# A change to a kernel

A Trainium2 kernel in Tile for eight cores. Each change is traced through the code before it is run; then its result is given, and at the end why.

## The inputs

From the reference program:

~~~python
kernel_name = 'mk_decoder_preln_d1_seqx_r4_d85932'
~~~

The reference program's inputs, by name, type and shape, before any split over the cores:

~~~text
x: bfloat16 [4, 512, 256]
ctx_1024: bfloat16 [4, 64, 256]
L0_attn_query_proj: bfloat16 [16, 16, 256]
L0_attn_key_proj: bfloat16 [16, 16, 256]
L0_attn_value_proj: bfloat16 [16, 64, 256]
L0_attn_output_proj: bfloat16 [256, 16, 64]
L0_xattn_fm_w: bfloat16 [16, 16]
L0_xattn_fm_b: bfloat16 [16]
L0_xattn_fc_w: bfloat16 [256, 512]
L0_xattn_fc_b: bfloat16 [256]
L0_ffn_W_r: bfloat16 [256, 256]
L0_ffn_W_k: bfloat16 [256, 256]
L0_ffn_W_v: bfloat16 [256, 256]
L0_ffn_mu_r: bfloat16 [256]
L0_ffn_mu_k: bfloat16 [256]
~~~

## The kernel

This version passes the check below.

~~~python
import ml_dtypes
import numpy as np
import concourse.bass as bass
from concourse import mybir
from concourse.libnrt import (
    PhysicalAddress,
    get_dma_mask_from_physical,
    logical_to_physical_core_id,
)
F = mybir.ActivationFunctionType
A = mybir.AluOpType
X = mybir.AxisListType.X
BF = mybir.dt.bfloat16
F32 = mybir.dt.float32
HF = mybir.dt.float16
POOL = mybir.EngineType.Pool
B_WO, B_FC, B_WV, B_RK, NB = 0, 8, 12, 14, 22
def input_shard_spec():
    ab = ("core_a", "core_b")
    every = ("core_a", "core_b", "hbm")
    return {
        "x": (ab, None, None),
        "ctx_1024": (ab, None, None),
        "L0_attn_query_proj": (None, "hbm", None),
        "L0_attn_key_proj": ("hbm", None, None),
        "L0_attn_value_proj": ("hbm", None, None),
        "L0_attn_output_proj": (every, None, None),
        "L0_xattn_fc_w": (every, None),
        "L0_ffn_W_r": (every, None),
        "L0_ffn_W_k": (every, None),
        "L0_ffn_W_v": (every, None),
    }
def _peer(arm, rank):
    lg = arm.logical - arm.logical % 8 + rank
    phys = logical_to_physical_core_id(lg % 128, arm.node_id_4, trn_type="TRN2")
    return PhysicalAddress.from_phys(phys), get_dma_mask_from_physical(arm.pa.phys, phys)
def _consts():
    c = np.zeros((128, 128 + 128 + 8 + 4 + 1), np.float32)
    i = np.arange(128)
    c[i, i] = 1.0
    c[:, 128:256] = i[:, None] // 16 == i[None, :] // 16
    c[:, 256:264] = i[:, None] // 16 == np.arange(8)[None, :]
    c[:, 264:268] = ((i[:, None] // 16) % 4 == np.arange(4)[None, :]) / 16.0
    c[:, 268] = np.where(i < 64, 1.0, -1.0)
    sel = np.zeros((16, 1024), np.float32)
    for h in range(16):
        sel[h, 64 * h : 64 * h + 64] = -1.0
    return c.astype(ml_dtypes.bfloat16), sel.astype(ml_dtypes.bfloat16), np.eye(128, dtype=np.float16)
def kernel(tc, ins, outs):
    nc = tc.nc
    out = outs[0]
    cst_np, sel_np, idh_np = _consts()
    cst_d = nc.inline_tensor(cst_np, name="cst_tab")
    sel_d = nc.inline_tensor(sel_np, name="sel_tab")
    idh_d = nc.inline_tensor(idh_np, name="idh_tab")
    ALL = [list(range(8))]
    with (
        tc.sbuf_pool(name="w", bufs=1) as wp,
        tc.sbuf_pool(name="wk", bufs=2) as kp,
        tc.psum_pool(name="px", bufs=1) as px,
        tc.manual_schedule(),
    ):
        def T(shape, dt, name):
            return wp.tile(shape, dt, name=name)
        xn = T([128, 4, 256], BF, "xn")
        cst = T([128, 269], BF, "cst")
        idh_t = T([128, 128], HF, "idh")
        sel = T([16, 1024], BF, "sel")
        wqk = T([128, 2, 256], BF, "wqk")
        wv = T([128, 4, 256], BF, "wv")
        wn = T([32, NB * 128], HF, "wn")
        wrk = T([32, 2, 256], HF, "wrk")
        mub = T([32, 2, 256], HF, "mub")
        fmw = T([16, 16], BF, "fmw")
        fmb_c = T([16, 1], BF, "fmb_c")
        fmb_r = T([1, 16], BF, "fmb_r")
        fcb = T([1, 256], BF, "fcb")
        ctx2 = T([128, 256], BF, "ctx2")
        xw = T([128, 2, 256], BF, "xw")
        g = T([128, 8, 2, 256], BF, "g")
        win = [T([128, 2, 256], HF, f"win{i}") for i in range(4)]
        all_w = T([128, 8, NB * 32], HF, "all_w")
        mine = T([128, NB * 32], HF, "mine")
        hrecv = T([128, 2], HF, "hrecv")
        hsend = T([128, 2], HF, "hsend")
        eps = T([128, 1], F32, "eps")
        ones = T([1, 128], BF, "ones")
        dum = T([128, 1], F32, "dum")
        zer = T([128, 512], BF, "zer")
        xr = ins["x"][0].rearrange("(t p) d -> p t d", p=128)
        nc.sync.dma_start(out=xn[:, 0:2, :], in_=xr[:, 0:2, :])
        nc.scalar.dma_start(out=xn[:, 2:4, :], in_=xr[:, 2:4, :])
        nc.sync.dma_start(out=cst[:], in_=cst_d[:, :])
        nc.scalar.dma_start(out=wqk[:, 1, :], in_=ins["L0_attn_key_proj"].rearrange("h k d -> (h k) d"))
        nc.sync.dma_start(out=wqk[:, 0, :], in_=ins["L0_attn_query_proj"].rearrange("k h d -> h k d"))
        nc.sync.dma_start(out=idh_t[:], in_=idh_d[:, :])
        nc.sync.dma_start(
            out=wv[:],
            in_=ins["L0_attn_value_proj"].rearrange("h v d -> (h v) d").rearrange("(t p) d -> p t d", p=128),
        )
        nc.gpsimd.dma_start(out=wn[:, 0:1024], in_=ins["L0_attn_output_proj"].rearrange("d h v -> d (h v)"))
        nc.gpsimd.dma_start(out=wn[:, 1024:1536], in_=ins["L0_xattn_fc_w"][:, :])
        nc.gpsimd.dma_start(out=wrk[:, 0, :], in_=ins["L0_ffn_W_r"][:, :])
        nc.gpsimd.dma_start(out=wrk[:, 1, :], in_=ins["L0_ffn_W_k"][:, :])
        nc.gpsimd.dma_start(
            out=mub[:, 0, :], in_=ins["L0_ffn_mu_r"].rearrange("(o p) -> o p", o=1).broadcast_to([32, 256])
        )
        nc.gpsimd.dma_start(
            out=mub[:, 1, :], in_=ins["L0_ffn_mu_k"].rearrange("(o p) -> o p", o=1).broadcast_to([32, 256])
        )
        nc.gpsimd.dma_start(out=wn[:, 1536:1792], in_=ins["L0_ffn_W_v"][:, :])
        nc.sync.dma_start(out=ctx2[0:64, :], in_=ins["ctx_1024"][0])
        nc.sync.dma_start(out=ctx2[64:128, :], in_=ins["ctx_1024"][0])
        nc.sync.dma_start(out=fmw[:], in_=ins["L0_xattn_fm_w"][:, :])
        nc.sync.dma_start(out=fmb_c[:], in_=ins["L0_xattn_fm_b"].rearrange("(p o) -> p o", o=1))
        nc.sync.dma_start(out=fmb_r[:], in_=ins["L0_xattn_fm_b"].rearrange("(o p) -> o p", o=1))
        nc.sync.dma_start(out=fcb[:], in_=ins["L0_xattn_fc_b"].rearrange("(o p) -> o p", o=1))
        nc.sync.dma_start(out=sel[:], in_=sel_d[:, :])
        pid = nc.sync.partition_id()
        half = pid & 1
        nc.sync.dma_start(out=xw[:], in_=ins["x"][0, bass.ds(half * 256, 256), :].rearrange("(t p) d -> p t d", p=128))
        ident = cst[:, 0:128]
        idh = idh_t[:]
        bmask = cst[:, 128:256]
        mk4 = cst[:, 264:268]
        nc.vector.memset(zer[:].bitcast(F32), 0.0)
        nc.vector.memset(eps[:], 1e-5)
        neg1 = T([128, 4], F32, "neg1")
        nc.vector.memset(neg1[:], -1.0)
        nc.scalar.activation(dum[:], eps[:], F.Abs_reciprocal_sqrt)
        nc.vector.memset(hrecv[:], 0.0)
        nc.vector.memset(ones[:], 1.0)
        vs = T([128, 8, 4, 2, 64], HF, "vs")
        for hi in range(2):
            nc.vector.memset(vs[:, hi::2, :, 1 - hi, :].bitcast(F32), 0.0)
        VB = T([128, 8, 2, 33], BF, "VB")
        cc_cm = tc.collective(
            replica_groups=ALL,
            shared_outs=[g[:], hrecv[:], all_w[:]] + [w_[:] for w_ in win],
            sems=8,
        )
        cc = cc_cm.__enter__()
        ps_cm = tc.psum_pool(name="ps", bufs=1)
        pp = ps_cm.__enter__()
        def S(shape=(128, 2, 512), dt=F32, name="s"):
            return pp.tile(list(shape), dt, name=name, tag="s", bufs=3)
        def O(shape=(128, 512), dt=F32, name="o"):
            return px.tile(list(shape), dt, name=name, tag="o", bufs=1)
        def PX(shape=(128, 512), dt=F32, name="o"):
            return px.tile(list(shape), dt, name=name, tag="x", bufs=1)
        def warm(n, dst, cols=512):
            for _ in range(n):
                nc.tensor.matmul(dst, zer[:, 0:128], zer[:, 0:cols])
        wt = PX(name="wt")
        warm(7, wt[:])
        mv = T([128, 4, 2], F32, "mv")
        rs = T([128, 4], F32, "rs")
        xh = T([128, 4, 256], HF, "xh")
        bn = T([128, 4, 6], F32, "bn")
        wqkT = T([128, 2, 2, 128], HF, "wqkT")
        wvT = T([128, 2, 512], HF, "wvT")
        xT = T([128, 2, 512], HF, "xT")
        def stats(t):
            nc.vector.bn_stats(bn[:, t, :], xn[:, t, :])
        def aggr(t):
            nc.vector.bn_aggr(mv[:, t, :], bn[:, t, :])
            nc.scalar.activation(rs[:, t : t + 1], mv[:, t, 1:2], F.Abs_reciprocal_sqrt, bias=eps[:])
        tpx = [S((128, 2, 256), HF, f"tpx{i}") for i in range(2)]
        def apply(t):
            nc.vector.tensor_scalar(
                xh[:, t, :], xn[:, t, :], mv[:, t, 0:1], rs[:, t : t + 1], op0=A.subtract, op1=A.mult
            )
        def tr_h(t):
            for b in range(2):
                nc.tensor.transpose(
                    tpx[t // 2][:, b, 128 * (t % 2) : 128 * (t % 2) + 128], xh[:, t, 128 * b : 128 * b + 128], idh
                )
        tpw = O((128, 2, 2, 128), BF, "tpw")
        for i in (1, 0):
            for b in range(2):
                nc.tensor.transpose(tpw[:, i, b, :], wqk[:, i, 128 * b : 128 * b + 128], ident)
        stats(0)
        stats(1)
        aggr(0)
        stats(2)
        aggr(1)
        stats(3)
        apply(0)
        tr_h(0)
        warm(1, wt[:])
        aggr(2)
        apply(1)
        tr_h(1)
        aggr(3)
        nc.scalar.copy(wqkT[:], tpw[:])
        nc.scalar.activation(dum[:], rs[:, 3:4], F.Exp, scale=-1.0)
        apply(2)
        tr_h(2)
        apply(3)
        def hmask(h, n=512):
            return cst[:, 256 + h : 257 + h].broadcast_to([128, n])
        qT = T([128, 512], HF, "qT")
        kT = T([128, 512], HF, "kT")
        kM = [T([128, 512], HF, f"kM{i}") for i in range(8)]
        pq_ = PX(name="pq_")
        pk_ = [O((128, 256), F32, "pk0"), S((128, 256), F32, "pk1")]
        tpv = S((128, 2, 512), BF, "tpv")
        def proj(i, dst, hf):
            for b in range(2):
                nc.tensor.matmul(
                    dst, wqkT[:, i, b, :], xT[:, b, 256 * hf : 256 * hf + 256], start=b == 0, stop=b == 1
                )
        tr_h(3)
        warm(1, wt[:])
        nc.vector.tensor_copy(xT[:, :, 0:256], tpx[0][:])
        nc.vector.tensor_copy(xT[:, :, 256:512], tpx[1][:])
        proj(1, pk_[0][:], 0)
        proj(0, pq_[:, 0:256], 0)
        proj(0, pq_[:, 256:512], 1)
        proj(1, pk_[1][:], 1)
        for b in range(2):
            for r in range(4):
                nc.tensor.transpose(tpv[:, b, 128 * r : 128 * r + 128], wv[:, r, 128 * b : 128 * b + 128], ident)
        nc.vector.tensor_tensor(kM[0][:, 0:256], pk_[0][:], hmask(0, 256), op=A.mult)
        nc.vector.tensor_scalar(qT[:], pq_[:], 0.25, None, op0=A.mult)
        nc.vector.tensor_tensor(kM[0][:, 256:512], pk_[1][:], hmask(0, 256), op=A.mult)
        nc.vector.tensor_copy(wvT[:, 0, :], tpv[:, 0, :])
        for i in range(2):
            nc.scalar.copy(kT[:, 256 * i : 256 * i + 256], pk_[i][:])
        nc.scalar.copy(wvT[:, 1, :], tpv[:, 1, :])
        def emit_kM(h, parts=1):
            n = 512 // parts
            for i in range(parts):
                nc.gpsimd.tensor_tensor(kM[h][:, n * i : n * i + n], kT[:, n * i : n * i + n], hmask(h, n), op=A.mult)
        vN = T([128, 4, 8, 64], HF, "vN")
        def emit_v(t):
            vv = (PX if t % 2 else O)(name="vv")
            if t == 1:
                warm(2, vv[:])
            for b in range(2):
                nc.tensor.matmul(
                    vv[:], xT[:, b, 128 * t : 128 * t + 128], wvT[:, b, :], start=b == 0, stop=b == 1
                )
            dst = vN[:, t].rearrange("p h v -> p (h v)")
            (nc.vector.tensor_copy if t < 2 else nc.scalar.copy)(dst, vv[:])
        def wsl(blk):
            return all_w[:, :, 32 * blk : 32 * blk + 32]
        WK = T([128, 2, 2, 256], HF, "WK")
        def emit_w_fold():
            wab = wn[:, B_RK * 128 :].rearrange("p (a i c) -> p a i c", a=2, i=2)
            nc.gpsimd.tensor_tensor(wab[:, 0], wrk[:], mub[:], op=A.mult)
            nc.gpsimd.tensor_tensor(wab[:, 1], wrk[:], wab[:, 0], op=A.subtract)
            wvb = wn[:, B_WV * 128 : B_RK * 128]
            nc.gpsimd.tensor_scalar(wvb, wvb, 0.5, None, op0=A.mult)
        tws = {}
        def emit_w_pack0():
            tws["w"] = PX((128, NB, 32), HF, "tw")
            for j in range(NB):
                nc.tensor.transpose(tws["w"][:, j, :], wn[:, 128 * j : 128 * j + 128], idh[0:32, 0:32])
        def emit_w_pack1():
            nc.scalar.copy(mine[:], tws["w"][:].rearrange("p a b -> p (a b)"))
            cc.remote_dma_broadcast_einops(all_w[:], mine[:], remote_sem=cc.sems[7], repeat="R p f -> S p R f")
        def emit_w_land():
            cc.wait_inc(cc.sems[7], 16, acquire=[all_w[:]])
            for ab in range(2):
                for c in range(2):
                    nc.gpsimd.tensor_copy(
                        WK[:, ab, c, :].rearrange("p (r j) -> p r j", r=8), wsl(B_RK + 4 * ab + 2 + c)
                    )
        B2 = T([128, 2, 2, 64], HF, "B2")
        bcol = T([128, 1], F32, "bcol")
        sgn = T([128, 1], F32, "sgn")
        KB = T([128, 4, 4, 64], BF, "KB")
        ctxT = T([128, 2, 128], HF, "ctxT")
        KT = T([128, 4, 64], BF, "KT")
        R16 = T([16, 8, 16], BF, "R16")
        FM = T([16, 8, 16], BF, "FM")
        br = T([1, 16, 16], BF, "br")
        def emit_ctx0():
            nc.gpsimd.tensor_copy(sgn[:], cst[:, 268:269])
            nc.gpsimd.memset(VB[:], 0.0)
            nc.gpsimd.memset(VB[0:64, :, 0, 32:33], 1.0)
            nc.gpsimd.memset(VB[64:128, :, 1, 32:33], 1.0)
            nc.gpsimd.tensor_copy(R16[:], ident[0:16, 0:16].unsqueeze(1).broadcast_to([16, 8, 16]))
            nc.gpsimd.tensor_copy(FM[:], fmw[:].unsqueeze(1).broadcast_to([16, 8, 16]))
            nc.gpsimd.tensor_copy(br[:], fmb_r[:].unsqueeze(1).broadcast_to([1, 16, 16]))
        def emit_ctx_t0():
            tws["c"] = PX((128, 2, 128), BF, "tw")
            for b in range(2):
                nc.tensor.transpose(tws["c"][:, b, :], ctx2[:, 128 * b : 128 * b + 128], ident)
        def emit_ctx_t1():
            nc.vector.tensor_copy(ctxT[:], tws["c"][:])
        def emit_ctx_b0():
            pc = tws["b"] = PX((128, 256), F32, "pc")
            r16 = R16[:].rearrange("p a b -> p (a b)")
            nc.tensor.matmul(pc[:, 0:128], FM[:].rearrange("p a b -> p (a b)"), r16)
            nc.tensor.matmul(pc[:, 128:129], r16, fmb_c[:])
        def emit_ctx_b1():
            pc = tws["b"]
            for s in range(2):
                nc.vector.scalar_tensor_tensor(
                    B2[:, :, s, :], pc[:, 0:128].rearrange("p (g e) -> p g e", g=2), 1.0 - 2 * s,
                    bmask.rearrange("p (g e) -> p g e", g=2), op0=A.mult, op1=A.mult,
                )
            nc.vector.tensor_tensor(bcol[:], pc[:, 128:129], sgn[:], op=A.mult)
        zs = T([128, 512], F32, "zs")
        def emit_ctx_z0():
            zc = tws["z"] = PX((128, 512), F32, "zc")
            for gq in range(4):
                nc.tensor.matmul(
                    zc[:, 256 + 64 * gq : 320 + 64 * gq], B2[:, gq % 2].rearrange("p s e -> p (s e)"),
                    ctxT[:, gq // 2, 0:64],
                )
            for b in range(2):
                zb = zc[:, 128 * b : 128 * b + 128]
                nc.tensor.matmul(zb, ones[:], br[:].rearrange("p a b -> p (a b)")[:, 0:128], start=True, stop=False)
                nc.tensor.matmul(
                    zb.rearrange("p (g e) -> p g e", g=2), ctxT[:, b, :], B2[:, :, 0, :], start=False, stop=True
                )
        def emit_ctx_z1():
            nc.vector.tensor_copy(zs[:], tws["z"][:])
        def emit_ctx_z2():
            zc = zs[:]
            nc.scalar.activation(KT[:].rearrange("p g k -> p (g k)"), zc[:, 256:512], F.Exp, bias=bcol[:])
            zv = zc[:, 0:256].rearrange("p (i h e) -> p i h e", i=8, h=2)
            for h in range(2):
                rows = slice(64 * h, 64 * h + 64)
                nc.scalar.activation(VB[rows, :, h, 0:16], zv[rows, :, h, :], F.Exp)
                nc.scalar.activation(VB[rows, :, h, 16:32], zv[rows, :, h, :], F.Exp, scale=-1.0)
        def emit_kb(gq):
            nc.gpsimd.tensor_tensor(
                KB[:, gq],
                KT[:, gq, :].unsqueeze(1).broadcast_to([128, 4, 64]),
                mk4.unsqueeze(2).broadcast_to([128, 4, 64]),
                op=A.mult,
            )
        sums = T([128, 8, 4], F32, "sums")
        rec = T([128, 8, 4], F32, "rec")
        nmx = T([128, 8, 4], F32, "nmx")
        E = [kp.tile([128, 4, 512], HF, name=f"E{i}", tag=f"E{i}", bufs=1) for i in range(3)]
        sc = {}
        def emit_S(gi):
            h, m2 = gi // 2, gi % 2
            sc[gi] = S(name="sc")
            for j in range(2):
                m = 2 * m2 + j
                nc.tensor.matmul(sc[gi][:, j, :], kM[h][:, 128 * m : 128 * m + 128], qT[:])
        def emit_max(gi):
            h, m2 = gi // 2, gi % 2
            nc.vector.tensor_reduce(nmx[:, h, 2 * m2 : 2 * m2 + 2], sc[gi][:], op=A.max, axis=X, negate=True)
        def emit_exp(gi):
            h, m2 = gi // 2, gi % 2
            for j in range(2):
                m = 2 * m2 + j
                nc.scalar.activation(
                    E[h % 3][:, m, :], sc[gi][:, j, :], F.Exp, bias=nmx[:, h, m : m + 1],
                    accum_out=sums[:, h, m : m + 1],
                )
        def emit_vs(h, eng, ms=slice(0, 4)):
            n = ms.stop - ms.start
            if h in (4, 5):
                nc.gpsimd.tensor_tensor(rec[:, h, ms], sums[:, h, ms], neg1[:], op=A.pow)
            else:
                nc.vector.reciprocal(rec[:, h, ms], sums[:, h, ms])
            eng.tensor_tensor(
                vs[:, h, ms, h % 2, :], vN[:, ms, h, :], rec[:, h, ms].unsqueeze(2).broadcast_to([128, n, 64]),
                op=A.mult,
            )
        po = [None]
        def emit_AV(h, ms=(0, 1, 2, 3), halves=(0, 1)):
            hi = h % 2
            if h < 6:
                if hi == 0:
                    po[0] = O(name="po")
                parts = [(po[0][:], slice(0, 512))]
            else:
                parts = []
                for i in halves:
                    if hi == 0 and ms[0] == 0:
                        po[0] = po[0] if i else {}
                        po[0][i] = S((128, 256), F32, "po")
                    parts.append((po[0][i][:], slice(256 * i, 256 * i + 256)))
            for m in ms:
                for p, sl in parts:
                    nc.tensor.matmul(
                        p, vs[:, h, m].rearrange("p a v -> p (a v)"), E[h % 3][:, m, sl],
                        start=hi == 0 and m == 0, stop=hi == 1 and m == 3,
                    )
        def emit_send(i):
            oT = kp.tile([128, 512], HF, name="oT")
            if i == 1:
                nc.scalar.copy(oT[:], po[0][:])
            elif i < 3:
                nc.vector.tensor_copy(oT[:], po[0][:])
            else:
                nc.vector.tensor_copy(oT[:, 0:256], po[0][0][:])
                nc.scalar.copy(oT[:, 256:512], po[0][1][:])
            for arm in tc.SwitchCoreId([POOL]):
                me = arm.logical % 8
                q = me % 2
                pa, mask = _peer(arm, me ^ 1)
                assert mask == 0xFFFF
                cc.remote_dma_fused(
                    [
                        bass.RemoteDMATransfer(
                            dma_engine_mask=mk,
                            src=oT[:, 256 * hf : 256 * hf + 256],
                            dst=bass.Dst(win[i][:, q, :], rid=to.rid, pnc=to.pnc, write_sem=cc.sems[i].sem),
                        )
                        for mk, hf, to in ((0x00FF, 1 - q, pa), (0xFF00, q, arm.pa))
                    ]
                )
        def emit_recv(i):
            cc.wait_inc(cc.sems[i], 16, acquire=[win[i][:]])
        emit_kM(1, 2)
        emit_kM(2)
        emit_w_fold()
        emit_kM(3)
        emit_S(0)
        emit_max(0)
        emit_S(1)
        emit_max(1)
        x1 = {}
        def emit_x1(t, pieces):
            if t not in x1:
                x1[t] = (PX if t == 1 else O)((128, 256), F32, f"x1{t}")
                nc.tensor.matmul(x1[t][:], ident, xw[:, t, :], start=True, stop=False, skip_group_check=True)
            for i in pieces:
                for q in range(2):
                    nc.tensor.matmul(
                        x1[t][:].rearrange("p (r j) -> p r j", r=8),
                        win[i][:, q, 128 * t : 128 * t + 128], wsl(B_WO + 4 * q + i),
                        start=False, stop=(i == 3 and q == 1), skip_group_check=True,
                    )
        for gi in range(16):
            h = gi // 2
            if gi + 2 < 16:
                emit_S(gi + 2)
            if gi == 13:
                emit_vs(6, nc.vector, slice(0, 2))
            elif gi == 14:
                emit_send(2)
                emit_vs(6, nc.vector, slice(2, 4))
            elif gi == 15:
                emit_vs(7, nc.vector, slice(0, 2))
            elif gi % 2 == 0 and h > 0:
                emit_vs(h - 1, nc.gpsimd)
                if 4 <= h + 3 < 8:
                    emit_kM(h + 3)
            if gi % 4 == 2 and 2 < gi < 14 and gi != 10:
                emit_send((gi - 6) // 4)
            emit_exp(gi)
            if gi == 10:
                emit_send(1)
            if gi == 0:
                emit_v(0)
                emit_v(1)
            if gi + 2 < 16:
                emit_max(gi + 2)
            if gi % 2 == 1 and 0 < h < 7:
                emit_AV(h - 1)
            if gi == 0:
                emit_v(2)
            elif gi == 1:
                emit_v(3)
            elif gi == 2:
                emit_w_pack0()
            elif gi == 3:
                emit_w_pack1()
                emit_ctx0()
            elif gi == 5:
                emit_ctx_t0()
            elif gi == 6:
                emit_ctx_t1()
            elif gi == 8:
                emit_ctx_b0()
            elif gi == 9:
                emit_ctx_b1()
            elif gi == 10:
                emit_ctx_z0()
            elif gi == 11:
                emit_ctx_z1()
            elif gi == 12:
                emit_w_land()
                emit_recv(0)
            elif gi == 13:
                emit_recv(1)
            elif gi == 14:
                emit_AV(6, (0, 1), (0,))
                emit_x1(1, (0, 1))
            elif gi == 15:
                emit_AV(6, (0, 1), (1,))
                emit_AV(6, (2, 3))
                emit_AV(7, (0, 1))
                emit_x1(0, (0, 1))
                emit_recv(2)
        emit_ctx_z2()
        emit_kb(0)
        emit_kb(1)
        emit_vs(7, nc.vector, slice(2, 4))
        emit_AV(7, (2, 3))
        emit_send(3)
        emit_kb(2)
        emit_kb(3)
        ps_cm.__exit__(None, None, None)
        pq_cm = tc.psum_pool(name="pq", bufs=1)
        pq = pq_cm.__enter__()
        def BG(shape, dt, name):
            return pq.tile(list(shape), dt, name=name, tag="b", bufs=4)
        def O2(shape, dt, name):
            return pq.tile(list(shape), dt, name=name, tag="o2", bufs=2)
        for t in (1, 0):
            emit_x1(t, (2,))
        nc.scalar.activation(dum[:], sums[:, 7, 3:4], F.Abs_reciprocal_sqrt)
        emit_recv(3)
        emit_x1(1, (3,))
        emit_x1(0, (3,))
        TT = (1, 0)
        mv_ = {t: T([128, 2], F32, f"mvp{t}") for t in TT}
        rs_ = {t: T([128, 1], F32, f"rsp{t}") for t in TT}
        bn_ = {t: T([128, 6], F32, f"bnp{t}") for t in TT}
        xq = {t: T([128, 256], HF, f"xq{t}") for t in TT}
        def ln_stats(t):
            nc.vector.bn_stats(bn_[t][:], x1[t][:])
            nc.vector.bn_aggr(mv_[t][:], bn_[t][:])
            nc.scalar.activation(rs_[t][:], mv_[t][:, 1:2], F.Abs_reciprocal_sqrt, bias=eps[:])
        def ln_apply(t):
            nc.vector.tensor_scalar(xq[t][:], x1[t][:], mv_[t][:, 0:1], rs_[t][:], op0=A.subtract, op1=A.mult)
        def tr_x(t):
            tq = O2((128, 2, 128), HF, "tq")
            for b in range(2):
                nc.tensor.transpose(tq[:, b, :], xq[t][:, 128 * b : 128 * b + 128], idh)
            return tq
        def fill(n):
            w_ = O2((128, 512), F32, "wt2")
            warm(n, w_[:])
        qTt, oTt = {}, {}
        UN = [(t, b) for t in TT for b in range(2)]
        wt2 = BG((128, 512), F32, "wt2")
        warm(5, wt2[:])
        for t in TT:
            ln_stats(t)
        for t in TT:
            ln_apply(t)
        nc.scalar.activation(dum[:], rs_[0][:], F.Exp, scale=-1.0)
        for t in TT:
            tq = tr_x(t)
            qTt[t] = kp.tile([128, 2, 128], HF, name="qTt")
            nc.vector.tensor_copy(qTt[t][:], tq[:])
        Q = {t: kp.tile([128, 4, 128], BF, name="Q") for t in TT}
        mx = {t: kp.tile([128, 16], BF, name="mx") for t in TT}
        mxT = {u_: kp.tile([8, 128], BF, name="mxT", bufs=4) for u_ in UN}
        ET = {t: kp.tile([128, 8, 128], BF, name="ET") for t in TT}
        ob = {t: kp.tile([128, 2, 8, 32], BF, name="ob") for t in TT}
        sn, st, u = {}, {}, {}
        def emit_Q(t, b):
            zq = O2((128, 2, 128), F32, "zq")
            for g2 in range(2):
                nc.tensor.matmul(zq[:, g2, :], B2[:, g2].rearrange("p s e -> p (s e)"), qTt[t][:, b, :])
            nc.scalar.activation(Q[t][:, 2 * b : 2 * b + 2, :], zq[:], F.Exp, bias=bcol[:])
        def emit_sn(t, b):
            sn[t, b] = BG((128, 2, 256), F32, "sn")
            for g2 in range(2):
                gq = 2 * b + g2
                nc.tensor.matmul(sn[t, b][:, g2, :], Q[t][:, gq, :], KB[:, gq].rearrange("p h k -> p (h k)"))
            nc.vector.tensor_reduce(
                mx[t][:, 8 * b : 8 * b + 8], sn[t, b][:].rearrange("p g (h k) -> p (g h) k", k=64), op=A.max, axis=X
            )
        def emit_tm(t, b, eng):
            tm = O2((8, 128), BF, "tm")
            nc.tensor.transpose(tm[:], mx[t][:, 8 * b : 8 * b + 8], ident)
            eng(mxT[t, b][:], tm[:])
        def emit_st_kb(t, b):
            st[t, b] = BG((128, 4, 128), F32, "st")
            for j in range(4):
                i = 4 * b + j
                c = 128 * (i % 2)
                nc.tensor.matmul(
                    st[t, b][:, j, :], KB[:, i // 2].rearrange("p h k -> p (h k)")[:, c : c + 128],
                    Q[t][:, i // 2, :], start=j == 0, stop=False, skip_group_check=True,
                )
        def emit_st_sel(t, b):
            for j in range(4):
                nc.tensor.matmul(
                    st[t, b][:, j, :], sel[0:8, 128 * j : 128 * j + 128], mxT[t, b][:], start=False, stop=True,
                    skip_group_check=True,
                )
            nc.scalar.activation(ET[t][:, 4 * b : 4 * b + 4, :], st[t, b][:], F.Exp)
        def emit_u(t, b):
            u[t, b] = BG((128, 4, 66), F32, "u")
            for j in range(4):
                i = 4 * b + j
                nc.tensor.matmul(
                    u[t, b][:, j, :], ET[t][:, i, :], VB[:, i].rearrange("p h f -> p (h f)"),
                    start=True, stop=True, skip_group_check=True,
                )
        def emit_ob(t, b):
            ru = kp.tile([128, 8], F32, name="ru")
            uv = u[t, b][:].rearrange("p j (h f) -> p (j h) f", f=33)
            nc.vector.reciprocal(ru[:], uv[:, :, 32])
            nc.vector.tensor_tensor(
                ob[t][:, b], uv[:, :, 0:32], ru[:].unsqueeze(2).broadcast_to([128, 8, 32]), op=A.mult
            )
        def emit_to(t, b, eng):
            obf = ob[t][:].rearrange("p b h f -> p (b h f)")
            if b == 0:
                oTt[t] = kp.tile([128, 4, 128], BF, name="oTt")
            to = O2((128, 2, 128), BF, "to")
            for c in range(2):
                nc.tensor.transpose(to[:, c, :], obf[:, 256 * b + 128 * c : 256 * b + 128 * c + 128], ident)
            eng(oTt[t][:, 2 * b : 2 * b + 2, :], to[:])
        def emit_fc(t, b):
            for c in (2 * b, 2 * b + 1):
                nc.tensor.matmul(
                    x1[t][:].rearrange("p (r j) -> p r j", r=8), oTt[t][:, c, :], wsl(B_FC + c),
                    start=False, stop=c == 3, skip_group_check=True,
                )
        emit_Q(1, 0)
        emit_Q(1, 1)
        emit_sn(1, 0)
        emit_Q(0, 0)
        emit_sn(1, 1)
        emit_Q(0, 1)
        emit_sn(0, 0)
        emit_sn(0, 1)
        for t in TT:
            nc.tensor.matmul(x1[t][:], ones[:], fcb[:], start=False, stop=False, skip_group_check=True)
        act, dve = nc.scalar.copy, nc.vector.tensor_copy
        emit_tm(1, 0, act)
        emit_st_kb(1, 0)
        emit_st_sel(1, 0)
        emit_tm(1, 1, dve)
        emit_st_kb(1, 1)
        emit_st_sel(1, 1)
        emit_tm(0, 0, dve)
        emit_st_kb(0, 0)
        emit_st_sel(0, 0)
        emit_tm(0, 1, dve)
        emit_u(1, 0)
        emit_st_kb(0, 1)
        emit_st_sel(0, 1)
        nc.scalar.activation(dum[:], ET[0][:, 7, 0:1], F.Abs_reciprocal_sqrt, bias=eps[:])
        emit_ob(1, 0)
        emit_u(1, 1)
        emit_to(1, 0, dve)
        emit_ob(1, 1)
        emit_u(0, 0)
        emit_fc(1, 0)
        emit_ob(0, 0)
        emit_to(1, 1, dve)
        emit_u(0, 1)
        emit_to(0, 0, dve)
        emit_ob(0, 1)
        emit_fc(1, 1)
        emit_to(0, 1, dve)
        ln_stats(1)
        emit_fc(0, 0)
        emit_fc(0, 1)
        xp = T([128, 2, 257], HF, "xp")
        y = T([128, 2, 256], BF, "y")
        kr_, ff, th_ = {}, {}, {}
        def emit_xp(t):
            tq = tr_x(t)
            if t == 1:
                nc.vector.tensor_copy(hsend[:], tq[:, :, 127])
            nc.vector.tensor_copy(xp[:, :, 1 + 128 * t : 129 + 128 * t], tq[:])
            if t == 1:
                for arm in tc.SwitchCoreId([POOL]):
                    me = arm.logical % 8
                    if me % 2 == 0:
                        pa, mask = _peer(arm, me ^ 1)
                        cc.remote_dma(
                            hrecv[:], hsend[:], remote_sem=cc.sems[4], pid=pa.pnc, routing_id=pa.rid,
                            dma_engine_mask=mask,
                        )
                    else:
                        cc.wait_inc(cc.sems[4], 16, acquire=[hrecv[:]])
        def emit_shift(t, ab):
            if ab == 0:
                ff[t] = [BG((128, 256), F32, "ff") for _ in range(2)]
            sl = slice(1 - ab + 128 * t, 129 - ab + 128 * t)
            for c in range(2):
                for d in range(2):
                    nc.tensor.matmul(
                        ff[t][0][:, 128 * d : 128 * d + 128], WK[:, ab, c, 128 * d : 128 * d + 128],
                        xp[:, c, sl], start=ab + c + d == 0, stop=ab == 1 and c == 1, skip_group_check=True,
                    )
            for c in range(2):
                nc.tensor.matmul(
                    ff[t][1][:].rearrange("p (r j) -> p r j", r=8), xp[:, c, sl],
                    wsl(B_RK + 4 * ab + c), start=ab + c == 0, stop=ab + c == 2,
                )
        def emit_ka(t):
            kr_[t] = kp.tile([128, 256], F32, name="kr")
            nc.scalar.activation(kr_[t][:], ff[t][0][:], F.Relu)
            ka = kp.tile([128, 2, 128], BF, name="ka")
            nc.scalar.activation(ka[:].rearrange("p d n -> p (d n)"), kr_[t][:], F.Square)
            kr_[t] = ka
        def emit_th(t):
            th_[t] = kp.tile([128, 256], F32, name="th")
            nc.scalar.activation(th_[t][:], ff[t][1][:], F.Tanh, scale=0.5)
        def emit_out(t):
            kv = O2((128, 256), F32, "kv")
            for d in range(2):
                nc.tensor.matmul(
                    kv[:].rearrange("p (r j) -> p r j", r=8), kr_[t][:, d, :], wsl(B_WV + d),
                    start=d == 0, stop=d == 1,
                )
            tmp = kp.tile([128, 256], F32, name="tmp")
            nc.vector.scalar_tensor_tensor(tmp[:], th_[t][:], 1.0, kv[:], op0=A.add, op1=A.mult)
            nc.vector.tensor_tensor(y[:, t, :], tmp[:], x1[t][:], op=A.add)
            for arm in tc.SwitchCoreId([POOL]):
                me = arm.logical % 8
                pa, mask = _peer(arm, 0)
                cc.remote_dma(
                    g[:, me, t, :], y[:, t, :], remote_sem=cc.sems[5 + t], pid=pa.pnc, routing_id=pa.rid,
                    dma_engine_mask=mask,
                )
        ln_apply(1)
        ln_stats(0)
        emit_xp(1)
        nc.scalar.activation(dum[:], rs_[0][:], F.Tanh)
        ln_apply(0)
        emit_shift(1, 0)
        emit_xp(0)
        emit_shift(1, 1)
        emit_ka(1)
        emit_th(1)
        emit_shift(0, 0)
        nc.vector.tensor_copy(xp[:, :, 0], hrecv[:])
        emit_out(1)
        emit_shift(0, 1)
        emit_ka(0)
        emit_th(0)
        emit_out(0)
        for t in TT:
            for arm in tc.SwitchCoreId([POOL, mybir.EngineType.SP]):
                me = arm.logical % 8
                if me == 0:
                    tot = 0
                    for r in range(8):
                        src, _ = _peer(arm, r)
                        tot += bin(get_dma_mask_from_physical(src.phys, arm.pa.phys)).count("1")
                    cc.wait_inc(cc.sems[5 + t], tot, acquire=[g[:, :, t, :]])
                    nc.sync.dma_start(
                        out=out.rearrange("b (h t p) d -> p (b h) t d", h=2, p=128)[:, :, t, :], in_=g[:, :, t, :]
                    )
        pq_cm.__exit__(None, None, None)
        cc_cm.__exit__(None, None, None)
~~~

## The check

Each version is built for the chip and then run in the instruction-level simulator with its race detector on. The run must end, and the outputs must be finite and agree with the reference within bounds. A version can fail by a data race, a semaphore race, a deadlock, NaN or inf, wrong values, a read of memory that it has not written, or a refusal by the build. The simulator fills memory that was never written with NaN and refuses most reads of bytes that still belong to an earlier tile. Tile gives a tile its slot at its first write; tiles of one tag take their slots in the order in which the code first writes them, while other ready work may be reordered; a deadlock over slots is found when the kernel is built. The race detector takes semaphore waits and drains, with what follows from them, as order. Queue order serves between TensorE's matmuls and transposes, except in the row-tile case below; on another engine it does not order a compute instruction's write after an earlier compute instruction's read, whatever the distance. It also counts as data races, when nothing orders them, two engines on one PSUM bank and 32-partition quadrant, reads included; two matmuls from different row tiles of one tiling mode into one bank and quadrant; and two Pool instructions in which different Q7 cores both read or both write the same 16 partitions, the cores being counted from each operand's start partition. A wait on an engine's compute instruction covers its earlier compute instructions. Most reads of SBUF or PSUM bytes last written under another tensor's name are refused, padding included.

## Change 1, to the kernel above

~~~diff
--- before.py
+++ after.py
@@ -202,8 +202,8 @@
         qT = T([128, 512], HF, "qT")
         kT = T([128, 512], HF, "kT")
         kM = [T([128, 512], HF, f"kM{i}") for i in range(8)]
-        pq_ = PX(name="pq_")
         pk_ = [O((128, 256), F32, "pk0"), S((128, 256), F32, "pk1")]
+        pq_ = [PX((128, 256), F32, "pq0"), S((128, 256), F32, "pq1")]
         tpv = S((128, 2, 512), BF, "tpv")
         def proj(i, dst, hf):
             for b in range(2):
@@ -215,14 +215,15 @@
         nc.vector.tensor_copy(xT[:, :, 0:256], tpx[0][:])
         nc.vector.tensor_copy(xT[:, :, 256:512], tpx[1][:])
         proj(1, pk_[0][:], 0)
-        proj(0, pq_[:, 0:256], 0)
-        proj(0, pq_[:, 256:512], 1)
+        proj(0, pq_[0][:], 0)
+        proj(0, pq_[1][:], 1)
         proj(1, pk_[1][:], 1)
         for b in range(2):
             for r in range(4):
                 nc.tensor.transpose(tpv[:, b, 128 * r : 128 * r + 128], wv[:, r, 128 * b : 128 * b + 128], ident)
         nc.vector.tensor_tensor(kM[0][:, 0:256], pk_[0][:], hmask(0, 256), op=A.mult)
-        nc.vector.tensor_scalar(qT[:], pq_[:], 0.25, None, op0=A.mult)
+        nc.vector.tensor_scalar(qT[:, 0:256], pq_[0][:], 0.25, None, op0=A.mult)
+        nc.scalar.activation(qT[:, 256:512], pq_[1][:], F.Copy, scale=0.25)
         nc.vector.tensor_tensor(kM[0][:, 256:512], pk_[1][:], hmask(0, 256), op=A.mult)
         nc.vector.tensor_copy(wvT[:, 0, :], tpv[:, 0, :])
         for i in range(2):
@@ -254,11 +255,13 @@
             nc.gpsimd.tensor_scalar(wvb, wvb, 0.5, None, op0=A.mult)
         tws = {}
         def emit_w_pack0():
+            wo = O(name="wo")
+            warm(2, wo[:])
             tws["w"] = PX((128, NB, 32), HF, "tw")
             for j in range(NB):
                 nc.tensor.transpose(tws["w"][:, j, :], wn[:, 128 * j : 128 * j + 128], idh[0:32, 0:32])
         def emit_w_pack1():
-            nc.scalar.copy(mine[:], tws["w"][:].rearrange("p a b -> p (a b)"))
+            nc.vector.tensor_copy(mine[:], tws["w"][:].rearrange("p a b -> p (a b)"))
             cc.remote_dma_broadcast_einops(all_w[:], mine[:], remote_sem=cc.sems[7], repeat="R p f -> S p R f")
         def emit_w_land():
             cc.wait_inc(cc.sems[7], 16, acquire=[all_w[:]])
@@ -318,7 +321,7 @@
                     zb.rearrange("p (g e) -> p g e", g=2), ctxT[:, b, :], B2[:, :, 0, :], start=False, stop=True
                 )
         def emit_ctx_z1():
-            nc.vector.tensor_copy(zs[:], tws["z"][:])
+            nc.scalar.copy(zs[:], tws["z"][:])
         def emit_ctx_z2():
             zc = zs[:]
             nc.scalar.activation(KT[:].rearrange("p g k -> p (g k)"), zc[:, 256:512], F.Exp, bias=bcol[:])
@@ -370,7 +373,7 @@
         def emit_AV(h, ms=(0, 1, 2, 3), halves=(0, 1)):
             hi = h % 2
             if h < 6:
-                if hi == 0:
+                if hi == 0 and ms[0] == 0:
                     po[0] = O(name="po")
                 parts = [(po[0][:], slice(0, 512))]
             else:
@@ -436,32 +439,32 @@
             h = gi // 2
             if gi + 2 < 16:
                 emit_S(gi + 2)
+            if gi % 2 == 0 and gi > 3:
+                emit_AV(h - 2, (2, 3))
             if gi == 13:
                 emit_vs(6, nc.vector, slice(0, 2))
             elif gi == 14:
+                emit_vs(6, nc.vector, slice(2, 4))
                 emit_send(2)
-                emit_vs(6, nc.vector, slice(2, 4))
             elif gi == 15:
                 emit_vs(7, nc.vector, slice(0, 2))
             elif gi % 2 == 0 and h > 0:
                 emit_vs(h - 1, nc.gpsimd)
                 if 4 <= h + 3 < 8:
                     emit_kM(h + 3)
-            if gi % 4 == 2 and 2 < gi < 14 and gi != 10:
-                emit_send((gi - 6) // 4)
+            if gi == 1:
+                emit_v(1)
             emit_exp(gi)
-            if gi == 10:
-                emit_send(1)
             if gi == 0:
                 emit_v(0)
-                emit_v(1)
             if gi + 2 < 16:
                 emit_max(gi + 2)
+            if gi in (6, 10):
+                emit_send((gi - 6) // 4)
             if gi % 2 == 1 and 0 < h < 7:
-                emit_AV(h - 1)
-            if gi == 0:
+                emit_AV(h - 1, (0, 1))
+            if gi == 1:
                 emit_v(2)
-            elif gi == 1:
                 emit_v(3)
             elif gi == 2:
                 emit_w_pack0()
@@ -491,8 +494,8 @@
             elif gi == 15:
                 emit_AV(6, (0, 1), (1,))
                 emit_AV(6, (2, 3))
+                emit_x1(0, (0, 1))
                 emit_AV(7, (0, 1))
-                emit_x1(0, (0, 1))
                 emit_recv(2)
         emit_ctx_z2()
         emit_kb(0)
@@ -586,6 +589,8 @@
                     skip_group_check=True,
                 )
             nc.scalar.activation(ET[t][:, 4 * b : 4 * b + 4, :], st[t, b][:], F.Exp)
+        def fz(n, i=0):
+            warm(n, ff[TT[i]][i][:], 256)
         def emit_u(t, b):
             u[t, b] = BG((128, 4, 66), F32, "u")
             for j in range(4):
@@ -615,6 +620,7 @@
                     x1[t][:].rearrange("p (r j) -> p r j", r=8), oTt[t][:, c, :], wsl(B_FC + c),
                     start=False, stop=c == 3, skip_group_check=True,
                 )
+        ff = {}
         emit_Q(1, 0)
         emit_Q(1, 1)
         emit_sn(1, 0)
@@ -622,43 +628,46 @@
         emit_sn(1, 1)
         emit_Q(0, 1)
         emit_sn(0, 0)
-        emit_sn(0, 1)
-        for t in TT:
-            nc.tensor.matmul(x1[t][:], ones[:], fcb[:], start=False, stop=False, skip_group_check=True)
         act, dve = nc.scalar.copy, nc.vector.tensor_copy
         emit_tm(1, 0, act)
         emit_st_kb(1, 0)
+        emit_tm(1, 1, act)
+        emit_sn(0, 1)
         emit_st_sel(1, 0)
-        emit_tm(1, 1, dve)
+        emit_tm(0, 0, dve)
         emit_st_kb(1, 1)
         emit_st_sel(1, 1)
-        emit_tm(0, 0, dve)
+        emit_tm(0, 1, dve)
         emit_st_kb(0, 0)
         emit_st_sel(0, 0)
-        emit_tm(0, 1, dve)
-        emit_u(1, 0)
         emit_st_kb(0, 1)
         emit_st_sel(0, 1)
         nc.scalar.activation(dum[:], ET[0][:, 7, 0:1], F.Abs_reciprocal_sqrt, bias=eps[:])
+        emit_u(1, 0)
         emit_ob(1, 0)
         emit_u(1, 1)
         emit_to(1, 0, dve)
         emit_ob(1, 1)
+        for t in TT:
+            nc.tensor.matmul(x1[t][:], ones[:], fcb[:], start=False, stop=False, skip_group_check=True)
         emit_u(0, 0)
         emit_fc(1, 0)
         emit_ob(0, 0)
         emit_to(1, 1, dve)
         emit_u(0, 1)
+        ff[1] = [BG((128, 256), F32, "ff") for _ in range(2)]
+        fz(1)
+        emit_ob(0, 1)
         emit_to(0, 0, dve)
-        emit_ob(0, 1)
         emit_fc(1, 1)
-        emit_to(0, 1, dve)
+        emit_to(0, 1, act)
         ln_stats(1)
         emit_fc(0, 0)
         emit_fc(0, 1)
+        fz(4)
         xp = T([128, 2, 257], HF, "xp")
         y = T([128, 2, 256], BF, "y")
-        kr_, ff, th_ = {}, {}, {}
+        kr_, th_ = {}, {}
         def emit_xp(t):
             tq = tr_x(t)
             if t == 1:
@@ -676,8 +685,6 @@
                     else:
                         cc.wait_inc(cc.sems[4], 16, acquire=[hrecv[:]])
         def emit_shift(t, ab):
-            if ab == 0:
-                ff[t] = [BG((128, 256), F32, "ff") for _ in range(2)]
             sl = slice(1 - ab + 128 * t, 129 - ab + 128 * t)
             for c in range(2):
                 for d in range(2):
@@ -719,10 +726,13 @@
         ln_apply(1)
         ln_stats(0)
         emit_xp(1)
+        ff[0] = [BG((128, 256), F32, "ff") for _ in range(2)]
         nc.scalar.activation(dum[:], rs_[0][:], F.Tanh)
         ln_apply(0)
+        fz(2, 1)
         emit_shift(1, 0)
         emit_xp(0)
+        fz(2, 1)
         emit_shift(1, 1)
         emit_ka(1)
         emit_th(1)
~~~

### Trace

1. Hunks in order.
- `pq_` splits into `pq0` (tag "x") and `pq1` (tag "s"). `qT[:, 256:512]` is now produced by an ACT Copy with scale 0.25.
- `emit_w_pack0` gains an "o" tile `wo` with two warm matmuls, and `mine` is copied on DVE.
- `zs` is copied on ACT.
- `emit_AV` makes `po` only at `ms[0] == 0`. Each `emit_AV` for h<6 becomes two halves, (0,1) at odd gi and (2,3) at the next even gi.
- `emit_v` and `emit_send` move, and `emit_x1(0)` goes before `emit_AV(7, (0, 1))`.
- The cross-attention order changes: tm, sn, st and u (tags "b" and "o2"), and the `fcb` matmuls.
- `ff` tiles are created early and warmed by `fz`. The `ff` allocation leaves `emit_shift`.

2. Tag "s" at the start has 3 slots of 2 banks. First writes run tpx0, tpx1, pq1 (`proj(0, pq_[1][:], 1)`), pk1, tpv, sc[0], sc[1], sc[2].
- tpx0, tpx1 and pq1 fill the slots. pk1 needs tpx0 released by `tensor_copy(xT[:, :, 0:256], ...)`, which is issued earlier. tpv needs tpx1, released by the second xT copy.
- sc[0] needs pq1 released by the ACT Copy, sc[1] needs pk1 released by the kM[0] product and a kT copy, and sc[2] needs tpv released by the two wvT copies. None of these readers waits on a later score matmul, so there is no cycle.

3. Is `qT` complete? DVE writes 0:256 from pq0 and ACT writes 256:512 from pq1, and `emit_S(0)` reads all 512. Both writers precede it under the name `qT`. The Trainium skill's ScalarE page gives func(scale*in+bias) and lets ScalarE read PSUM, so 0.25*q is the same value. The destination is SBUF, so the PSUM narrow-write rule does not apply. pq0 and pq1 lie in different banks.

4. Tag "x" runs wt, pq0, v1, v3, tw, c, b, z, x1[1]. Tag "o" runs tpw, pk0, v0, v2, wo, po(0,1), po(2,3), po(4,5), x1[0].
- wt's last write is `warm(1, wt[:])` before the projections, so pq0 can take the bank. v1 at gi=1 waits only for the DVE read of pq0.
- v2 waits for v0's DVE copy, and v3 for v1's DVE copy.
- wo at gi=2 waits for v2's ACT copy, which sits behind `emit_exp(1)`. That needs scores from gi=-1, the prologue `emit_S(1)`. wo has no reader, so its release hangs on its own matmuls, and po at gi=3 follows.
- tw waits for v3's ACT copy. tw is then read by DVE, and `c` at gi=5 waits for that. z is read by ACT at gi=11, and x1[1] at gi=14 follows.

5. Is vN ready for head 0? `emit_vs(0, nc.gpsimd)` stands at gi=2. v0 is emitted at gi=0, and v1, v2 and v3 at gi=1. All four writes precede.

6. AV by hand.
- gi=3: AV(0,(0,1)) creates po with start at m=0. gi=4: `emit_AV(h - 2, (2, 3))` with h=2 gives AV(0,(2,3)). gi=5: AV(1,(0,1)). gi=6: AV(1,(2,3)), with stop at m=3.
- Middle: gi=7 gives AV(2,(0,1)), gi=8 AV(2,(2,3)), gi=9 AV(3,(0,1)), gi=10 AV(3,(2,3)).
- Last: gi=11 AV(4,(0,1)), gi=12 AV(4,(2,3)), gi=13 AV(5,(0,1)), gi=14 h=7 gives AV(5,(2,3)). Heads 6 and 7 keep their own calls. Each (h, m) with h<6 appears once.

7. Does an exp overwrite E before the late half reads it? AV(h-2,(2,3)) at gi=2h reads E[(h-2)%3]. The next writer of that tile is head h+1, at gi=2h+2. For h=6: AV(4) reads E[1] at gi=12 and head 7 writes E[1] at gi=14. The reads come first in program order, so Tile makes the write wait for them. `vs` is kept per head, so it is not reused.

8. Does a send read an unfinished po, or the wrong one?
- send(0) at gi=6 follows AV(1,(2,3)) in the same trip. The next po is created at gi=7.
- send(1) at gi=10 follows AV(3,(2,3)), before gi=11's po.
- send(2) at gi=14 follows AV(5,(2,3)) at the top of that trip. `po[0] = po[0] if i else {}` runs later, in AV(6,(0,1),(0,)), so `po[0][:]` is still the tile.
- `gi in (6, 10)` indexes (gi-6)//4 = 0 and 1, so the sends are still 0, 1, 2, 3, and each window semaphore still has its one send per core before its `emit_recv`.

9. The gi=14 DVE queue is vs(6, 2:4), then the oT copy. The first needs exp(13), already issued. The second needs AV(5,(2,3)), whose vs(5) was emitted on Pool at gi=12 ahead of `emit_w_land`. x1[0] at gi=15 waits for that oT copy and for win[0], win[1] and all_w, acquired at gi=12 and 13. Nothing among those waits on gi=15 PE work of the same core. A peer core issues the same sequence, so its send(1) precedes its own recv(1).

10. Tag "s" at the tail: po6[0] takes sc[13]'s slot after exp(13), and po6[1] at gi=15 takes sc[14]'s after exp(14). Moving x1(0) ahead of AV(7,(0,1)) touches a different bank, so the open po groups are unaffected.

11. Tag "b", 4 banks, first writes: wt2, sn10, sn11, sn00, st10, sn01, st11, st00, st01, u10, u11, u00, u01, ff[1][0], ff[0][1], ff[1][1], ff[0][0].
- In rotation, sn01 needs the reduce of sn10, st11 that of sn11, st00 that of sn00, and st01 the exp of st10. u10 needs the reduce of sn01, u11 the exp of st11, u00 the exp of st00, and u01 the exp of st01.
- ff[1][0] needs ob(1,0), emitted before `fz(1)`. ff[0][1], ff[1][1] and ff[0][0] need ob(1,1), ob(0,0) and ob(0,1), all emitted before `fz(2, 1)`. If st01 took sn01's bank instead, its reduce is earlier too. No wait points forward.

12. Tag "o2", 2 banks: tm10, tm11, tm00, tm01, to10, to11, to00, to01, tq(1), tq(0), kv. tm00 needs the ACT copy of tm10, and tm01 the ACT copy of tm11. ACT issues both ahead of the exp of st10, and neither transpose depends on that exp. tm(0,1) also needs the reduce of sn(0,1), which is emitted before it. to00 needs the DVE copy of to10, and to01 that of to11. tq(1) needs the DVE copy of to00, and tq(0) the ACT copy of to01.

13. Could sn(0,1), placed between `emit_st_kb(1, 0)` and `emit_st_sel(1, 0)`, clear st's bits? The Trainium skill's PSUM page says a first_mm clears only its own bank. sn01 and the transposes lie in other banks while st10 is live, so the sel matmuls accumulate.

14. Do the fz writes corrupt ff? `fz(1)` and `fz(4)` write ff[1][0] before `emit_shift(1, 0)`. Both `fz(2, 1)` calls write ff[TT[1]][1] = ff[0][1] before `emit_shift(0, 0)`. Each shift opens its bank with start, which clears the bits of all 256 columns, so the d=1 columns overwrite the warm zeros. The second fz falls inside the open ff[1] groups but in another bank. `ff[0]` is bound after `emit_xp(1)` and before its first use, and `ff = {}` runs before any call of `fz`.

15. Does fcb moved later still count? It precedes `emit_fc(1, 0)` and comes after both ln_apply reads, with start False on x1's set bits. ln_stats(1) follows fc(1,1). The sum is unchanged.

16. Engine changes. `mine` is copied by DVE from PSUM to SBUF, and `zs` by ACT from PSUM before its Exp reads, which Tile orders. to(0,1) is copied by ACT before fc(0,1) reads it. No Pool compute was added. The SBUF tiles are the same.

17. Weighing: no fault was found. The riskiest new access is the late AV half ahead of send and E reuse, closed by `if gi % 2 == 0 and gi > 3:` standing before `emit_exp(gi)` and `emit_send((gi - 6) // 4)`. The forecast is a pass. What remains open is a builder rule not visible in the printed lines.

Verdict before the run: it passes the check (chance of passing: 88 in 100).

### Result

The version passed the check.

## Why change 1 passed

A near version read memory that it had not written, or went out of bounds:

~~~text
concourse.bass_interp.WorkerFailure: Worker process crashed during simulation: 1 (exit code 1), 2 (exit code 1), 3 (exit code 1), 4 (exit code 1), 5 (exit code 1), 6 (exit code 1), 7 (exit code 1), 8 (exit code 1)
Worker 1 raised RuntimeError: Attempt to read data for psum tensor po_384 (id: 24) accessed memory that's potentially conflicting with
- po_369 (line 148, id: 22)
(The other workers' errors are in this exception's `raised`, and on stderr.)
~~~

From that version to this one:

~~~diff
--- before.py
+++ after.py
@@ -374,5 +374,5 @@
             hi = h % 2
             if h < 6:
-                if hi == 0:
+                if hi == 0 and ms[0] == 0:
                     po[0] = O(name="po")
                 parts = [(po[0][:], slice(0, 512))]
~~~

The easiest place to break is the split `emit_AV`. For an even head below 6, each head now makes two calls, `emit_AV(h - 1, (0, 1))` and later `emit_AV(h - 2, (2, 3))`. The guard `if hi == 0 and ms[0] == 0:` allocates `po` only in the first call, so the second adds m=2 and m=3 to the same accumulator.

The near version differs only in that line, reading `if hi == 0:`. There the (2,3) call makes a second `O(name="po")`. Tag "o" has `bufs=1`, so that tile takes the bank of the first. Its matmuls have `start=hi == 0 and m == 0` false, so they accumulate, which reads PSUM still holding the earlier tile's data. The message says this: `po_384` was read while its bytes conflict with `po_369`. That these two are the late-half and early-half tiles of one head is likely; the message names neither call.

The deciding rule, that most reads of bytes last written under another tile are refused, comes from the check, and the message shows it for this read. The skill's PSUM page adds that a matmul without first_mm adds where the bit is set. Elsewhere the early `ff` tiles are safe because `emit_shift` opens each bank with `start=ab + c + d == 0` or `start=ab + c == 0`.

On a chip. No chip run of this version is shown, and a pass in the simulator leaves that open.

The trace in hindsight. The forecast was right. Step 6 decided it: AV(0,(0,1)) creates `po` and AV(0,(2,3)) continues it, as the guard provides; the near version's run confirms that this is the sensitive line.

Step 4 mislabels one thing in "That needs scores from gi=-1, the prologue `emit_S(1)`": there is no trip gi=-1, since `emit_S(1)` stands before the loop; the dependence of `emit_exp(1)` on it is real. Step 4's "v2 waits for v0's DVE copy" and "v3 for v1's DVE copy" hold, since `t < 2` picks DVE.

Step 11 assumes a rotation of the four "b" banks, a guess about slot choice, though it tests one alternative. Step 12's list of tag "o2" is incomplete: two `tq` and four `zq` tiles are written before tm10, so in rotation tm10 and tm11 wait for the Exp reads of the last two `zq` tiles, which are emitted earlier, and `emit_out` makes two `kv` tiles. Step 14's "Each shift opens its bank with start" holds only for the shifts with ab=0; those with ab=1 accumulate. The pass settles the doubts over the slots of tags "b", "o2", "s", "x" and "o": no deadlock was found. It also settles the builder rule left open in step 17.

To carry over. When an accumulation that allocates its PSUM tile inside the helper is split over several calls, check that only the call issuing the `start` matmul allocates, and that every later call and the reader use that same tile.
